# A change to a kernel

A Trainium2 kernel in raw Bass. Each change is traced through the code before it is run; then its result is given, and at the end why.

## The inputs

From the reference program:

~~~python
kernel_name = 'mk_conv_attn_hybrid_d4_conv_nhwc768_r4_392624'
~~~

The reference program's inputs, by name, type and shape:

~~~text
x: float32 [8, 32, 32, 192]
L0_conv_Wqkv: float32 [192, 576]
L0_conv_bqkv: float32 [576]
L0_conv_Wproj: float32 [192, 192]
L0_conv_bproj: float32 [192]
L0_conv_rel_pos_h: float32 [64, 16]
L0_conv_rel_pos_w: float32 [64, 16]
L1_conv_qkv_w: float32 [144, 48]
L1_conv_proj_w: float32 [192, 192]
L1_conv_proj_b: float32 [192]
L2_attn_w_qkv: float32 [192, 576]
L2_attn_w_proj: float32 [192, 192]
L2_attn_b_proj: float32 [192]
L2_ffn_Wd: float32 [16, 192]
L2_ffn_Wg: float32 [4, 16]
L2_ffn_We: float32 [4, 16, 16]
L2_ffn_be: float32 [4, 16]
L2_ffn_Wu: float32 [192, 16]
L2_ffn_gamma: float32 [192]
L3_attn_Wq: float32 [192, 192]
L3_attn_Wk: float32 [192, 192]
L3_attn_Wv: float32 [192, 192]
L3_attn_Wp: float32 [192, 192]
L3_attn_bp: float32 [192]
L3_attn_tvk: float32 [30, 16]
L3_attn_thk: float32 [30, 16]
L3_attn_tvv: float32 [30, 16]
L3_attn_thv: float32 [30, 16]
L3_ffn_gate_w: float32 [192, 6]
L3_ffn_gate_b: float32 [6]
L3_ffn_w1: float32 [6, 192, 768]
L3_ffn_b1: float32 [6, 768]
L3_ffn_w2: float32 [6, 768, 192]
L3_ffn_b2: float32 [6, 192]
~~~

## The kernel

This version passes the check below. Parts that the changes do not touch are left out, as marked.

~~~python
from contextlib import ExitStack
import numpy as np
import concourse.bass as bass
from concourse import mybir
F32 = mybir.dt.float32
BF16 = mybir.dt.bfloat16
U32, I32 = mybir.dt.uint32, mybir.dt.int32
ALU = mybir.AluOpType
ACT = mybir.ActivationFunctionType
AX = mybir.AxisListType.X
B, HW, C = 8, 1024, 192
NH, D = 12, 16
P = 128
# ... lines 14 to 17 left out
class Stage:
# ... lines 19 to 25 left out
    def sb(self, name, shape, dt=F32):
        return self.ctx.enter_context(self.nc.sbuf_tensor(f"{self.name}_{name}", shape, dt))
    def ps(self, name, shape, dt=F32):
        return self.ctx.enter_context(self.nc.psum_tensor(f"{self.name}_{name}", shape, dt))
    def sem(self, name):
        self.sems.append(self.nc.alloc_semaphore(name=f"{self.name}_{name}"))
# ... lines 32 to 38 left out
def bc(ap, axis, n):
    shape = list(ap.shape)
    shape.insert(axis, n)
    return ap.unsqueeze(axis).broadcast_to(shape)
class Norm:
    def __init__(self, st, kind, eps, X, ident, gavg, J, bank, filled, emptied, rows=CG, early=False):
        self.early = early
        self.kind, self.eps, self.X, self.ident, self.gavg = kind, eps, X, ident, gavg
        self.J, self.bank, self.filled, self.emptied = J, bank, filled, emptied
# ... lines 48 to 126 left out
        def step(ins, n):
            ins.then_inc(self.s_chain, 1)
            dve.wait_ge(self.s_chain, CH * b + n)
# ... lines 130 to 159 left out
def project_flat(nc, X, flat, cst, Wqkv):
    J, NB = 4 + 2 * T, 6
    COLS = ((0, 2 * C), (2 * C, 3 * C))
    with Stage(nc, "flat") as st:
# ... lines 164 to 170 left out
        rows = [st.sb(f"rows{i}", [P, 4, 3 * C]) for i in range(2)]
        s_w = st.sem("weights_loaded")
        s_ones = st.sem("ones_ready")
        s_st = [st.sem(f"rows{i}_stored") for i in range(2)]
        block = st.block()
        @block.sync
        def _(sp):
            sp.dma_start(w[:, :, :], Wqkv).then_inc(s_w, 16)
            with sp.Fori(0, B) as b:
                for i in range(2):
                    for e in range(2):
                        sp.wait_ge(emptied[e], J // 2 * b + 2 + 4 * (i + 1))
                    for c in range(3):
                        sp.dma_start(flat[c, b, 512 * i:512 * i + 512, :].rearrange("(t p) c -> p t c", p=P),
                                     rows[i][:, :, c * C:(c + 1) * C]).then_inc(s_st[i], 16)
# ... lines 186 to 206 left out
        def empty(eng, which, copy, b):
            for t in range(T):
# ... lines 209 to 213 left out
                copy(rows[t // 4][:, t % 4, c0:c1], bank(n)[:, 0:c1 - c0]).then_inc(emptied[which], 1)
# ... lines 215 to 226 left out
        one = [(a, 32 * a, 1, 32) if axis == 0 else (a, a, 32, 32) for a in range(32)]
        cuts = [(a, a + 4) for a in range(0, 32, 4)]
    elif axis == 0:
        one = [(32 - a, 1 + 31 * a, 1, 31) for a in range(33)]
        cuts = [(0, 3)] + [(a, min(a + 4, 33)) for a in range(3, 33, 4)]
    else:
        one = [(30 - c, 1 + c, 31, 33) for c in range(31)]
# ... lines 234 to 244 left out
def relative_terms(nc, kind, scr, w):
# ... lines 246 to 250 left out
    NG = G * NI
# ... lines 252 to 254 left out
    J, NB, NU = len(jobs), 8, 2
    with Stage(nc, f"{kind}R") as st:
# ... lines 257 to 303 left out
        def _(pool):
            first, rows, cols = (0, 32, 32) if kind == "L0" else (1, 33, 31)
            for gr in range(B // NI):
# ... lines 307 to 311 left out
                nc.gpsimd.tensor_copy(qC[u][:, :, first:HW].rearrange("p g (c a) -> p g c a", c=cols),
                                      qT[u][:, :, first:HW].rearrange("p g (a c) -> p g c a", a=rows)).then_inc(s_qc, 1)
# ... lines 314 to 359 left out
        def turned(buf, tok0, step, cnt, runs):
# ... lines 361 to 369 left out
def project_heads(nc, kind, X, VH, scr, cst, w):
# ... lines 371 to 373 left out
    NB = 6
    with Stage(nc, f"{kind}A") as st:
# ... lines 376 to 477 left out
        def empty(eng, which, b, last):
# ... lines 479 to 484 left out
            for n in range(NQ + which, J, 2):
# ... lines 486 to 515 left out
                if kind == "L3" and which == 1 and n == NV + 1:
                    eng.wait_ge(emptied[0], J // 2 * b + NV // 2 + 1)
                    v0 = VH[0:1, bass.ds(b * NH, NH), 0, :]
                    nc.vector.tensor_tensor(v0, v0, bc(firstv[:, 0, :], 1, NH), ALU.add).then_inc(s_fv, 1)
                    eng.wait_ge(s_fv, 2 * b + 1)
                    nc.vector.tensor_tensor(v0, v0, bc(firstv[:, 1, :], 1, NH), ALU.add).then_inc(s_fv, 1)
# ... lines 522 to 547 left out
def attend(nc, kind, VH, scr, cst):
# ... lines 549 to 556 left out
    NU, HQ, NPT, NR = NBUF, 512, 6, 3
# ... lines 558 to 560 left out
    HALF = (0, 64)
    with Stage(nc, f"{kind}B") as st:
# ... lines 563 to 576 left out
        R = st.ps("R", [P, 2 * NR, HQ])
# ... lines 578 to 606 left out
        def pos(eng, s, v):
            if not isinstance(v, int) or v > 0:
                eng.wait_ge(s, v)
# ... lines 610 to 618 left out
        def ahead(H, u, i, n, N=NU):
# ... lines 620 to 751 left out
                def step(ins, s, n):
                    ins.then_inc(s, 1)
                    pool.wait_ge(s, 4 * H + n)
                    pool.sem_inc(s_passed, 1)
# ... lines 756 to 787 left out
        def _(pe):
            pe.wait_ge(s_oh, 1)
            pe.wait_ge(s_one, 1)
            def max_scores(pair, H, u, t):
# ... lines 792 to 794 left out
                for h in range(2):
                    rows = slice(HALF[h], HALF[h] + 64)
# ... lines 797 to 799 left out
            def scores(u, j, kp, f):
                pair = score_pair(u, j)
                for part, (n, side) in enumerate(((64, 0), (64, 0), (64, 0), (MH, 1))):
                    for h in range(2):
                        rows = slice(HALF[h], HALF[h] + n)
# ... lines 805 to 807 left out
            def max_rows(H, u, bank):
# ... lines 809 to 811 left out
                nc.tensor.transpose(O[0:T, bank, 0:P], nmax[:, u % 2, :], cst["ident"][:, :]).then_inc(s_mt, 1)
# ... lines 813 to 904 left out
        def _(dve):
# ... lines 906 to 913 left out
            def normalise(H, bank):
# ... lines 915 to 920 left out
                nc.vector.tensor_tensor(ON[bank][:, :, :].rearrange("p (f q) d -> p f q d", f=2), o[:, :, :, 0:D],
                                        den.to_broadcast([P, 2, 4, D]), ALU.mult).then_inc(s_on, 1)
# ... lines 923 to 941 left out
def project_out(nc, name, X, source, Wp, bp, cst):
    with Stage(nc, name) as st:
        J, NB = 4 + T, 6
# ... lines 945 to 973 left out
        def _(pool):
            pool.wait_ge(s_w, 32)
            with pool.Fori(0, B) as b:
                xb = X[:, bass.ds(b * T, T), :]
                nc.gpsimd.tensor_tensor(xb, xb, bc(bias[:, :], 1, T), ALU.add).then_inc(s_b, 1)
# ... lines 979 to 991 left out
                            mm = nc.tensor.transpose(ring[0:CG, n, q * P:(q + 1) * P], src, cst["ident"][:, :])
# ... lines 993 to 1016 left out
        def _(dve):
            with dve.Fori(0, B) as b:
# ... lines 1019 to 1022 left out
                for t in range(T):
                    dve.wait_ge(filled, J * b + 4 + t + 1)
                    xt = X[:, b * T + t, :]
                    nc.vector.tensor_tensor(xt, xt, ring[:, (4 + t) % NB, 0:C], ALU.add).then_inc(s_add, 1)
def project_dilated(nc, X, planes, cst, Wqkv):
    MT = 3
    J, NB = 4 + 2 * MT * 2, 6
# ... lines 1030 to 1078 left out
def attend_dilated(nc, planes, y, cst):
# ... lines 1080 to 1083 left out
    HQ = 512
    ROWS = 16
    GR = 32 * R3
    with Stage(nc, "L1B") as st:
# ... lines 1088 to 1092 left out
        part = [st.sb(f"av{i}", [P, R3, HQ]) for i in range(2)]
# ... lines 1094 to 1108 left out
        Y = st.ps("Y", [P, 512])
# ... lines 1110 to 1129 left out
        s_y = st.sem("unit_normalised")
        s_out = [st.sem(f"unit_stored{i}") for i in range(2)]
        block = st.block()
        def pos(eng, s, v):
            if v > 0:
                eng.wait_ge(s, v)
# ... lines 1136 to 1143 left out
        def _(sp):
# ... lines 1145 to 1151 left out
            def store(U):
                sp.wait_ge(s_y, U + 1)
# ... lines 1154 to 1218 left out
                    mm = nc.tensor.matmul(Y[:, :], cst["ident"][:, :], acc[U % 2][:, c, :], start=(c == 0), stop=(c == R3 - 1))
# ... lines 1220 to 1224 left out
                    mm = nc.tensor.transpose(YT[:, t * P:(t + 1) * P], Ysb[U % 2][:, t, :], cst["ident"][:, :])
# ... lines 1226 to 1256 left out
        def _(act):
# ... lines 1258 to 1277 left out
            def copy_sums(U):
                act.wait_ge(s_id, U + 1)
                pos(act, s_ty, U - 1)
                nc.scalar.copy(Ysb[U % 2][:, :, :], Y[:, :].rearrange("k (p t) -> k t p", t=4)).then_inc(s_ye, 1)
# ... lines 1282 to 1300 left out
        def _(dve):
# ... lines 1302 to 1306 left out
            def step(ins):
                count[0] += 1
                ins.then_inc(s_ch, 1)
                dve.wait_ge(s_ch, count[0])
            def shift(U):
# ... lines 1312 to 1315 left out
                nc.vector.tensor_tensor(E_[U % 2][:, :, :, :], sc.rearrange("p (t k l) -> p t k l", t=4, k=KK),
                                        bc(mx[:, :, :], 2, KK), ALU.subtract).then_inc(s_sub, 1)
# ... lines 1318 to 1340 left out
            def normalise(U):
                dve.wait_ge(s_ty, U + 1)
                pos(dve, s_out[U % 2], 16 * (U // 2))
                nc.vector.tensor_tensor(yst[U % 2][:, :, :, :].rearrange("p l t d -> p t l d"),
                                        YT[:, :].rearrange("p (t l d) -> p t l d", t=4, l=PL),
                                        sm[U % 3][:, :, :].to_broadcast([P, 4, PL, D]), ALU.mult).then_inc(s_y, 1)
# ... lines 1347 to 1363 left out
def landmark_scores(nc, X, QT, BKall, K2, T3, cst, w):
    J, NB = 4 + 8 + T, 4
    with Stage(nc, "L2A") as st:
# ... lines 1367 to 1408 left out
        s_ev = st.sem("pool_sum_wait_passed")
# ... lines 1410 to 1419 left out
        def _(pool):
            pool.wait_ge(s_w, NW)
            with pool.Fori(0, B) as b:
# ... lines 1423 to 1425 left out
                pool.sem_inc(s_ev, 1)
                nc.gpsimd.tensor_tensor(xb, xb, V[:, :, :], ALU.add).then_inc(s_pool, 1)
                pool.wait_ge(s_pool, 2 * b + 1)
                pool.sem_inc(s_ev, 1)
                nc.gpsimd.tensor_tensor(xb, xb, bc(bias[:, :], 1, T), ALU.add).then_inc(s_pool, 1)
# ... lines 1431 to 1470 left out
                            mm = nc.tensor.transpose(TR[:, q, :], k3[:, t * P:(t + 1) * P], cst["ident"][0:CG, 0:CG])
# ... lines 1472 to 1526 left out
        def _(dve):
# ... lines 1528 to 1530 left out
            def image(b, last):
# ... lines 1532 to 1546 left out
                nc.vector.tensor_tensor(E2[:, :, :], SX[:, 0:G, 0:CG], bc(other[:, :], 1, G), ALU.add).then_inc(s_a2, 1)
# ... lines 1548 to 1572 left out
def landmark_inverse(nc, K2, T3, M2, cst):
    NC_, GC, ITER = 4, NGRP // 4, 6
    with Stage(nc, "L2B") as st:
# ... lines 1576 to 1600 left out
                    mm = nc.tensor.transpose(ps[:, 0, c, g * CG:(g + 1) * CG], K2[:, c * GC + g, :], cst["ident"][0:CG, 0:CG])
# ... lines 1602 to 1659 left out
        def _(dve):
# ... lines 1661 to 1668 left out
            with dve.Fori(0, ITER) as it:
                for e, p in enumerate((0, 2, 3)):
                    for c in range(NC_):
                        dve.wait_ge(s_pe, it * 24 + PRE + 4 * p + c + 1)
                        nc.vector.scalar_tensor_tensor(out=chunk(A, c), in0=out(p, c), scalar=-1.0,
                                                       in1=bc(eyes[:, e, :], 1, GC), op0=ALU.mult, op1=ALU.add).then_inc(s_d, 1)
def landmark_outputs(nc, X, QT, BKall, M2, cst, Wp):
    J = 20
    with Stage(nc, "L2C") as st:
        ring = st.ps("ring", [P, 8, 512])
        q2 = st.sb("q2", [CG, G, HW])
        B2, Ms = st.sb("B2", [CG, G, CG]), st.sb("Ms", [CG, G, CG])
# ... lines 1681 to 1752 left out
        def _(dve):
            with dve.Fori(0, B) as b:
                for n in range(4):
# ... lines 1756 to 1759 left out
                    nc.vector.tensor_tensor(E_[:, n, :].rearrange("p (h l) -> p h l", l=LM), s,
                                            mx[:, n, :].to_broadcast([P, 24, LM]), ALU.subtract).then_inc(s_sub, 1)
                for n in range(4):
# ... lines 1763 to 1768 left out
                    nc.vector.tensor_tensor(e, e, sm[:, n, :].to_broadcast([P, 24, LM]), ALU.mult).then_inc(s_k1, 1)
# ... lines 1770 to 1772 left out
                for t in range(T):
                    dve.wait_ge(filled, J * b + 12 + t + 1)
                    xt = X[:, b * T + t, :]
                    nc.vector.tensor_tensor(xt, xt, ring[:, (12 + t) % 8, 0:C], ALU.add).then_inc(s_add, 1)
def low_rank_experts(nc, X, cst, w):
    R, NE, J = 16, 4, 4
    RP = 32
    LW = NE + NE * R
    with Stage(nc, "L2F") as st:
# ... lines 1782 to 1809 left out
        s_o = st.sem("out_product")
# ... lines 1811 to 1819 left out
        def _(pe):
            pe.wait_ge(s_w, 96)
            pe.wait_ge(s_pre, 1)
            with pe.Fori(0, B) as b:
# ... lines 1824 to 1832 left out
                    mm = nc.tensor.transpose(HT[0:RP, t // 4, t % 4 * P:(t % 4 + 1) * P], hs[:, t, :], cst["ident"][:, :])
# ... lines 1834 to 1842 left out
                    mm = nc.tensor.transpose(HT[0:RP, t // 4, t % 4 * P:(t % 4 + 1) * P], full[:, t, :], cst["ident"][:, :])
# ... lines 1844 to 1846 left out
                for t in range(T):
                    if t >= 4:
                        pe.wait_ge(s_add, T * b + t - 3)
                    nc.tensor.matmul(ring[:, t % 4, 0:C], fT[:, t * P:(t + 1) * P], wu[:, :], start=True, stop=True).then_inc(s_o, 1)
        @block.scalar
        def _(act):
            norm.act_std(nc, act, 0)
            def image(b, last):
                norm.act(nc, act, b)
                act.wait_ge(s_h, b + 1)
                nc.scalar.activation(hs[:, :, 0:R], L[:, 0, 0:T * R].rearrange("p (t r) -> p t r", t=T), ACT.Gelu).then_inc(s_g, 1)
# ... lines 1858 to 1869 left out
        def _(dve):
# ... lines 1871 to 1879 left out
            def image(b, last):
                def step(ins, n):
                    ins.then_inc(s_ch, 1)
                    dve.wait_ge(s_ch, 9 * b + n)
# ... lines 1884 to 1895 left out
                V.tensor_tensor(e_[:, :, :], lo, mx[:, :].to_broadcast([P, T, NE]), ALU.subtract).then_inc(s_sh, 1)
# ... lines 1897 to 1908 left out
                V.tensor_reduce(cb[:, :, :], pr[:, :, :].rearrange("p t (e r) -> p t r e", e=NE), AX, ALU.add).then_inc(s_ls, 1)
# ... lines 1910 to 1915 left out
                for t in range(T):
                    dve.wait_ge(s_o, T * b + t + 1)
                    xt = X[:, b * T + t, :]
                    V.tensor_tensor(xt, xt, ring[:, t % 4, 0:C], ALU.add).then_inc(s_add, 1)
# ... lines 1920 to 1922 left out
def relative_outputs(nc, X, scr, cst, w):
    ROWS, COLS, K3, TILES = 33, 31, 3, 4
# ... lines 1925 to 1927 left out
    RB, XB, WB = 2, 3, 3
    with Stage(nc, "L3C") as st:
# ... lines 1930 to 1939 left out
        sums = [st.sb(f"sums{i}", [P, NH, HW]) for i in range(2)]
# ... lines 1941 to 1958 left out
        def pos(eng, s, v):
            if v > 0:
                eng.wait_ge(s, v)
# ... lines 1962 to 1964 left out
        def _(sp):
# ... lines 1966 to 1968 left out
            def load_reciprocals(b):
                for c in range(TILES):
                    h = b * NH + K3 * c
                    sp.dma_start(inv[32 * c:32 * c + D, :, :], bc(scr["rden"][h:h + K3, :], 0, D)).then_inc(s_il, 16)
# ... lines 1973 to 1992 left out
        def _(pool):
            nc.gpsimd.memset(inv[:, :, :], 1.0).then_inc(s_one, 1)
            pool.wait_ge(s_w, 80)
            for b in range(B):
                xb = X[:, b * T:(b + 1) * T, :]
                nc.gpsimd.tensor_tensor(xb, xb, bc(bias[:, :], 1, T), ALU.add).then_inc(s_b, 1)
        @block.tensor
        def _(pe):
# ... lines 2001 to 2032 left out
            def outputs(b):
                for t in range(T):
                    n = T * b + t
                    pe.wait_ge(s_nm, 2 * b + t // 4 + 1)
                    pos(pe, s_oa, n - WB + 1)
                    for k in range(K3):
                        mm = nc.tensor.matmul(out_bank[:, n % WB, 0:C], oT[b % 2][:, k, t * P:(t + 1) * P], wp[:, k, :],
# ... lines 2040 to 2048 left out
        def _(act):
            for b in range(B):
                pos(act, s_of, T * (b - 1))
                for g, (y0, y1) in enumerate(BY_ROW):
# ... lines 2053 to 2058 left out
        def _(dve):
# ... lines 2060 to 2065 left out
            def add_outputs(b):
                dve.wait_ge(s_b, b + 1)
                for t in range(T):
                    n = T * b + t
                    dve.wait_ge(s_of, n + 1)
                    xt = X[:, b * T + t, :]
                    nc.vector.tensor_tensor(xt, xt, out_bank[:, n % WB, 0:C], ALU.add).then_inc(s_oa, 1)
            def add_columns(b):
                dve.wait_ge(s_rc, NY * (b + 1))
                o = oT[b % 2]
                for g, (x0, x1) in enumerate(BY_COL):
                    n = NX * b + g
                    first = int(g == 0)
                    run = ROWS * (x1 - x0)
# ... lines 2080 to 2084 left out
                    nc.vector.tensor_tensor(dst, dst, src[:, :, 0:run].rearrange("p k (x y) -> p k x y", y=ROWS),
# ... lines 2086 to 2088 left out
                dve.wait_ge(s_il, 16 * TILES * (b + 1))
                for f in range(2):
                    half = oT[b % 2][:, :, 512 * f:512 * f + 512]
                    nc.vector.tensor_tensor(half, half, inv[:, :, 512 * f:512 * f + 512], ALU.mult).then_inc(s_nm, 1)
            for b in range(B):
                if b >= 1:
                    add_outputs(b - 1)
# ... lines 2096 to 2102 stand in the diff
def experts(nc, X, cst, w, scr):
    NE, F = 6, 768
    FM = F // P
    NG, NB = len(ROUTES), 4
    NT = [route_tiles(n) for _, n in ROUTES]
    FIRST = [sum(NT[:g]) for g in range(NG + 1)]
# ... lines 2109 to 2117 stand in the diff
        TRP = st.ps("TRP", [P, 512])
        RT = st.ps("RT", [P, 512])
        GP = [OUT[:, 0, :], OUT[:, 1, :], TRP[:, :]]
        XN = st.sb("xn", [P, B * T, C])
# ... lines 2122 to 2147 stand in the diff
        s_ch = st.sem("vector_step")
        s_aggr = st.sem("mean_var_ready")
        s_std = st.sem("std_ready")
        s_tok = st.sem("normalised")
        s_tp = st.sem("normalised_transposed")
        s_cp = [st.sem("transpose_copied_scalar"), st.sem("transpose_copied_vector")]
        s_gp = st.sem("gate_product")
# ... lines 2155 to 2163 left out
        s_xl = [st.sem(f"rows_loaded{i}") for i in range(NB)]
        s_tr = st.sem("rows_transposed")
        s_xt = st.sem("rows_transpose_copied")
        s_hid = st.sem("hidden_product")
        s_gelu = st.sem("hidden_ready")
        s_o = st.sem("out_product")
        s_ev = st.sem("out_copied")
        s_y = [st.sem(f"out_stored{i}") for i in range(NB)]
# ... lines 2172 to 2174 left out
        def pos(eng, s, v):
            if v > 0:
                eng.wait_ge(s, v)
        def group_of(i):
            return max(g for g in range(NG) if FIRST[g] <= i)
        @block.sync
        def _(sp):
            for dst, src in ((gw[:, :, :], w["gate_w"].rearrange("(k c) n -> c k n", k=G)), (gb[:, :], w["gate_b"].broadcast_to([P, NE])),
                             (rank[:, :], cst["rank"]), (below[:, :], cst["below"]), (before[:, :], cst["before"]),
                             (thr[:, :], cst["thresholds"]), (upto[:, :, :], cst["upto"]), (iota[:, :], cst["iota"])):
                sp.dma_start(dst, src).then_inc(s_w, 16)
# ... lines 2186 to 2202 stand in the diff
                    sp.wait_ge(s_rt, g + 1)
                pos(sp, s_ev, i - NB + 1)
                e = sp.value_load(EID[g][0:1, i - FIRST[g]:i - FIRST[g] + 1], min_val=0, max_val=NE - 1)
                sp.dma_start(WB[i % NB][:, :], w["w"][bass.ds(e, 1), :, :].rearrange("o p n -> (o p) n")).then_inc(s_wl[i % NB], 16)
# ... lines 2207 to 2214 stand in the diff
                if i + 1 < TILES:
                    load_rows(i + 1)
                load_weights(i)
                if i >= NB:
                    store(i - NB)
            for i in range(TILES - NB, TILES):
                store(i)
        @block.gpsimd
        def _(pool):
            nc.gpsimd.memset(ones[:, :], 1.0)
# ... lines 2225 to 2231 stand in the diff
                                                     XN[:, t, :], None).then_inc(s_sc[g], 16)
            for g, (b0, n) in enumerate(ROUTES):
                for q in range(NB):
                    pool.wait_ge(s_y[q], 16 * len([i for i in range(FIRST[g + 1]) if i % NB == q]))
                pos(pool, s_cb, 2 * b0)
                for t in range(b0 * T, (b0 + n) * T):
                    for k, dst in enumerate((XN[:, t, :], Y2[:, t - b0 * T, :])):
                        nc.gpsimd.indirect_dma_start(dst, None, scr[f"outs{g}"],
                                                     bass.IndirectOffsetOnAxis(POS[k][:, t:t + 1], 0)).then_inc(s_gat[t // 4], 16)
        @block.tensor
        def _(pe):
            pe.wait_ge(s_w, 128)
            pe.wait_ge(s_set, 1)
            def normalised(b):
# ... lines 2246 to 2248 left out
                for n in range(4):
                    k, half = n // 2, n % 2
                    for q in range(4):
                        mm = nc.tensor.transpose(H[0:CG, n, q * P:(q + 1) * P], XN[:, b * T + half * 4 + q, k * CG:(k + 1) * CG],
                                                 cst["ident"][:, :])
                    mm.then_inc(s_tp, 1)
            def gates(b):
# ... lines 2256 to 2258 left out
                for t in range(T):
                    c = ((b - ROUTES[g][0]) * T + t) * NE
                    for k in range(G):
                        mm = nc.tensor.matmul(GP[g][:, c:c + NE], xnT[b % 2][:, k, t * P:(t + 1) * P], gw[:, k, :],
                                              start=(k == 0), stop=(k == 1))
                mm.then_inc(s_gp, 1)
            def ranks(g):
# ... lines 2266 to 2268 left out
                for e in range(NE):
                    mm = nc.tensor.matmul(RT[0:n, CNT + e:CNT + e + 1], M[:, 0:n, e], ones[:, 0:1], start=True, stop=True)
                mm.then_inc(s_ct, 1)
                pe.wait_ge(s_u, g + 1)
                nc.tensor.matmul(RT[:, 0:(n + 1) * NE], ones[0:n, :], U[0:n, 0:n + 1, :].rearrange("p t e -> p (t e)"),
                                 start=True, stop=False, skip_group_check=True)
                nc.tensor.matmul(RT[:, 0:n * NE], below[:, :], M[:, 0:n, :].rearrange("p t e -> p (t e)"),
                                 start=False, stop=True, skip_group_check=True).then_inc(s_rk, 1)
            def turn(i):
# ... lines 2278 to 2299 stand in the diff
            def outs(i):
# ... lines 2301 to 2310 stand in the diff
            for b in range(B):
                if b + 1 < B:
                    normalised(b + 1)
                gates(b)
                if b - 1 in ends:
                    ranks(ends.index(b - 1))
            ranks(NG - 1)
# ... lines 2318 to 2320 left out
            for i in range(TILES):
# ... lines 2322 to 2325 left out
                outs(i)
        @block.scalar
        def _(act):
# ... lines 2329 to 2339 left out
            ends = [b0 + n - 1 for b0, n in ROUTES]
            std(0)
            std(1)
            for b in range(B):
                if b + 2 < B:
                    std(b + 2)
                copies(b)
                if b - 1 in ends:
# ... lines 2348 to 2361 stand in the diff
            dve.wait_ge(s_w, 128)
            dve.wait_ge(s_set, 1)
            VE = nc.vector
            count = [0]
            def step(ins):
                count[0] += 1
                ins.then_inc(s_ch, 1)
                dve.wait_ge(s_ch, count[0])
            def stats(b):
                for t in range(T):
                    i = VE.bn_stats(st6[b % 2][:, t, :], X[:, b * T + t, :])
                step(i)
                for t in range(T):
                    i = VE.bn_aggr(mv[b % 2][:, t, :], st6[b % 2][:, t, :])
                step(i)
                VE.tensor_scalar(rstd[b % 2][:, :], mv[b % 2][:, :, 1], LN_EPS, None, ALU.add).then_inc(s_aggr, 1)
            def normalise(b):
                dve.wait_ge(s_std, b + 1)
                step(VE.reciprocal(rstd[b % 2][:, :], rstd[b % 2][:, :]))
                for t in range(T):
                    i = VE.tensor_scalar(XN[:, b * T + t, :], X[:, b * T + t, :], mv[b % 2][:, t, 0:1], rstd[b % 2][:, t:t + 1],
                                         ALU.subtract, ALU.mult)
                i.then_inc(s_tok, 1)
            def copies(b):
                for n in (1, 3):
                    dve.wait_ge(s_tp, 4 * b + n + 1)
                    VE.tensor_copy(xnT[b % 2][:, n // 2, 512:HW], H[0:CG, n, :]).then_inc(s_cp[1], 1)
            def top(oh, src, m, n):
                step(VE.tensor_reduce(m, src, AX, ALU.max))
                step(VE.tensor_tensor(oh, src, m.to_broadcast([P, n, NE]), ALU.is_ge))
                step(VE.tensor_tensor(oh, oh, bc(rank[:, :], 1, n), ALU.mult))
                step(VE.tensor_reduce(pm[:, 0:n], oh, AX, ALU.max))
                step(VE.tensor_tensor(oh, oh, pm[:, 0:n].to_broadcast([P, n, NE]), ALU.is_equal))
            def route(g):
                b0, images = ROUTES[g]
                n, t0, nt = T * images, T * b0, NT[g]
                s, o1, o2, both, v, c = (x[:, 0:n, :] for x in (S, oh1, oh2, M, V, tmp))
                dve.wait_ge(s_gp, b0 + images)
                step(VE.tensor_tensor(s, GP[g][:, 0:n * NE].rearrange("p (t e) -> p t e", t=n), bc(gb[:, :], 1, n), ALU.add))
                top(o1, s, m1[:, 0:n], n)
                step(VE.scalar_tensor_tensor(out=s, in0=o1, scalar=-1e30, in1=s, op0=ALU.mult, op1=ALU.add))
                top(o2, s, m2[:, 0:n], n)
                VE.tensor_tensor(e_[:, 0:n], m2[:, 0:n], m1[:, 0:n], ALU.subtract).then_inc(s_df, 1)
                VE.tensor_tensor(both, o1, o2, ALU.add).then_inc(s_m, 1)
                dve.wait_ge(s_ex, g + 1)
                w1g, w2g = gate[0][:, t0:t0 + n], gate[1][:, t0:t0 + n]
                step(VE.tensor_scalar(w1g, e_[:, 0:n], 1.0, None, ALU.add))
                step(VE.reciprocal(w1g, w1g))
                VE.tensor_tensor(w2g, e_[:, 0:n], w1g, ALU.mult)
                dve.wait_ge(s_ct, g + 1)
# ... lines 2412 to 2418 stand in the diff
                step(VE.tensor_tensor(BS[:, :], IN[:, :], TL[:, :], ALU.subtract))
                step(VE.scalar_tensor_tensor(out=v, in0=bc(BS[:, :], 1, n), scalar=float(TILE),
                                             in1=RT[:, 0:n * NE].rearrange("p (t e) -> p t e", t=n), op0=ALU.mult, op1=ALU.add))
                for k, o in enumerate((o1, o2)):
                    step(VE.tensor_tensor(c, o, v, ALU.mult))
                    step(VE.tensor_reduce(pf[:, 0:n], c, AX, ALU.add))
                    VE.tensor_copy(POS[k][:, t0:t0 + n], pf[:, 0:n])
                step(VE.tensor_tensor(e5[:, 0:nt, :], iota[:, 0:nt].to_broadcast([P, nt, NE - 1]), bc(IN[:, 0:NE - 1], 1, nt), ALU.is_ge))
                step(VE.tensor_reduce(ef[:, 0:nt], e5[:, 0:nt, :], AX, ALU.add))
                VE.tensor_copy(EID[g][:, :], ef[:, 0:nt]).then_inc(s_rt, 1)
            def combine(j):
                dve.wait_ge(s_gat[j], 128)
                g = max(g for g in range(NG) if 2 * ROUTES[g][0] <= j)
                for t in range(4 * j, 4 * j + 4):
                    i = VE.scalar_tensor_tensor(out=X[:, t, :], in0=XN[:, t, :], scalar=gate[0][:, t:t + 1], in1=X[:, t, :],
                                                op0=ALU.mult, op1=ALU.add)
                step(i)
                for t in range(4 * j, 4 * j + 4):
                    i = VE.scalar_tensor_tensor(out=X[:, t, :], in0=Y2[:, t - T * ROUTES[g][0], :], scalar=gate[1][:, t:t + 1],
                                                in1=X[:, t, :], op0=ALU.mult, op1=ALU.add)
                i.then_inc(s_cb, 1)
            ends = [b0 + n - 1 for b0, n in ROUTES]
# ... lines 2441 to 2447 left out
                    normalise(b + 1)
                copies(b)
                if b - 1 in ends:
                    route(ends.index(b - 1))
            route(NG - 1)
            when = {}
# ... lines 2454 to 2465 stand in the diff
                if i + 2 < TILES:
# ... lines 2467 to 2474 stand in the diff
                combine(j)
INPUTS = {}
def build(nc, w, out):
    with ExitStack() as ctx:
        X = ctx.enter_context(nc.sbuf_tensor("X", [P, B * T, C], F32))
        ident = ctx.enter_context(nc.sbuf_tensor("ident", [P, P], F32))
        gavg = ctx.enter_context(nc.sbuf_tensor("gavg", [CG, CG], F32))
        cst = {"ident": ident, "gavg": gavg}
        for k in ("marksL0", "marksL3", "tailL0", "tailL3", "gatherL0", "planesum", "close", "spread", "block64", "block1", "blockneg", "eyes", "rank", "routed", "below", "before", "thresholds", "upto", "iota"):
# ... lines 2484 to 2486 left out
        with nc.Block() as block:
            @block.sync
            def _(sp):
# ... lines 2490 to 2492 left out
                sp.dma_start(ident[:, :], w["ident"]).then_inc(s_in, 16)
# ... lines 2494 to 2497 left out
        def part(prefix):
            return {k[len(prefix):]: v for k, v in w.items() if k.startswith(prefix)}
        scr = {"q": dram("scr_q", [HEADS, D, HW]), "k": dram("scr_k", [HEADS, D, HW]),
               "rel0": dram("scr_rel0", [HEADS // 3, 99, HW]), "rel1": dram("scr_rel1", [HEADS // 3, 96, HW])}
# ... lines 2502 to 2506 left out
        with nc.sbuf_tensor("VH0", [P, HEADS, T, D], F32) as VH:
            project_flat(nc, X, scr["flat"], cst, w["L0_Wqkv"])
            project_heads(nc, "L0", X, VH, scr, cst, part("L0_"))
            relative_terms(nc, "L0", scr, part("L0_"))
# ... lines 2511 to 2517 left out
        with ExitStack() as held:
            QT = held.enter_context(nc.sbuf_tensor("L2_QT", [CG, NGRP, HW], F32))
            BK, K2, T3, M2 = (held.enter_context(nc.sbuf_tensor(f"L2_{n}", [CG, NGRP, CG], F32)) for n in ("BK", "K2", "T3", "M2"))
            landmark_scores(nc, X, QT, BK, K2, T3, cst, part("L2_"))
            landmark_inverse(nc, K2, T3, M2, cst)
            landmark_outputs(nc, X, QT, BK, M2, cst, w["L2_Wproj"])
        low_rank_experts(nc, X, cst, part("L2F_"))
        scr["sumsL3"] = dram("scr_sumsL3", [HEADS, P, HW])
        scr["den"], scr["rden"] = dram("scr_den", [2, HEADS, HW]), dram("scr_rden", [HEADS, HW])
        with nc.sbuf_tensor("VH3", [P, HEADS, T, D], F32) as VH:
            project_heads(nc, "L3", X, VH, scr, cst, part("L3_"))
            relative_terms(nc, "L3", scr, part("L3_"))
            attend(nc, "L3", VH, scr, cst)
        relative_outputs(nc, X, scr, cst, part("L3_"))
        for g, (_, n) in enumerate(ROUTES):
            scr[f"rows{g}"] = dram(f"scr_rows{g}", [TILE * route_tiles(n), C])
            scr[f"outs{g}"] = dram(f"scr_outs{g}", [TILE * route_tiles(n), C])
        experts(nc, X, cst, part("L3F_"), scr)
# ... lines 2536 to 2542 left out
def constants():
    c = {"ident": np.eye(P, dtype=np.float32)}
    g = np.arange(CG) // 6
    c["gavg"] = ((g[:, None] == g[None, :]) / 6.0).astype(np.float32)
    m = np.arange(HW)
    k = np.arange(32)[:, None]
    key = T * (m % P) + m // P
    mine = np.concatenate([8 * np.arange(4)[:, None] + first + np.arange(4)[None, :] for first in (0, 4)]).reshape(32, 1)
    c["marksL0"] = key_marks(key // 32 == 31 - k, key % 32 == 31 - mine, (16, 0))
    row, col = np.where(m > 0, (m - 1) // 31, -1), np.where(m > 0, (m - 1) % 31, -1)
    c["marksL3"] = key_marks(np.concatenate([col == np.arange(31)[:, None], row[None, :] == 16]), row == np.arange(33)[:, None], (0, 17))
    c["tailL0"] = np.zeros((P, T, 16), np.float32)
    c["tailL0"][:, :, 0] = 1
    c["gatherL0"] = np.kron(np.eye(2, dtype=np.float32), np.tile(np.eye(32, 17, dtype=np.float32), (2, 1)))
    side = np.where(m < 512, 0, 16)
    own = (row - side == np.arange(17)[:, None]) & (row >= 0)
    cols = (col == np.arange(30)[:, None])
    every = np.ones((1, HW), bool)
    c["tailL3"] = np.ascontiguousarray(np.concatenate([cols, every, own]).astype(np.float32).T.reshape(T, P, 48).transpose(1, 0, 2))
    ch = np.arange(P) // D
    three = np.arange(3)
    c["planesum"] = (ch[:, None, None] * 1 + 8 * three[None, :, None] == np.arange(32)[None, None, :]).astype(np.float32)
    slot = np.where(np.arange(96) % 32 < 24, np.arange(96) // 32 * 24 + np.arange(96) % 32, -1)
    c["close"] = (slot[:, None] == np.arange(72)[None, :]).astype(np.float32)
    c["spread"] = (np.arange(96)[:, None, None] % 32 == 8 * three[None, :, None] + ch[None, None, :]).astype(np.float32)
    hd = np.arange(CG) // LM
    same = (hd[:, None] == hd[None, :]).astype(np.float32)
    c["block1"], c["block64"], c["blockneg"] = same, same / (HW // LM), (1 - same) * np.float32(-1e30)
    c["eyes"] = np.stack([k * np.eye(CG, dtype=np.float32) for k in (7, 15, 13)], 1)
    c["rank"] = np.tile(np.arange(6, 0, -1, dtype=np.float32), (P, 1))
# ... lines 2573 to 2579 stand in the diff
    return c
def key_marks(both, own, first):
    half = [np.concatenate([both[:, 512 * h:512 * h + 512], own[first[h]:first[h] + 16, 512 * h:512 * h + 512],
                            np.zeros((D, 512), bool)]) for h in range(2)]
    return np.concatenate(half).astype(np.float32)
def row_values(rows):
    o = np.zeros((2, 64, 34, 32), np.float32)
    o[:, :D, :, :D] = np.eye(D, dtype=np.float32)[:, None, :]
    for h in range(2):
        idx = np.clip(16 * h + np.arange(17)[:, None] - np.arange(33)[None, :], -14, 14) + 15
        o[h, 47:64, :33, :D] = rows[idx]
        o[h, 47:64, 33, :D] = rows[0]
    return o.reshape(P, 34, 32)
def column_values(rows):
    idx = np.clip(np.arange(31)[:, None] - np.arange(31)[None, :], -14, 14) + 15
    idx = np.concatenate([idx, np.zeros((31, 1), int)], 1)
    o, last = (np.zeros((2, 64, 32, 32), np.float32) for _ in range(2))
    o[:, 16:46, :, :D], last[:, 16:46, :, :D] = rows[idx[0:30]], rows[idx[30]]
    o[0, 47:64, :, :D], o[1, 46, :, :D] = rows[idx[30]], rows[idx[30]]
    return o.reshape(P, 32, 32), last.reshape(P, 32, 32)
def head_table(rows):
    o = np.zeros((6, D, 2, len(rows), 3), np.float32)
    for h in range(6):
        o[h, :, h // 3, :, h % 3] = rows.T
    return o.reshape(CG, 2, -1)
def layouts(i):
    o = {"x": i["x"].reshape(B, HW, C)}
    e = np.arange(3 * D)
    order = (e % D) * 3 + e // D
    cols = np.stack([h * 3 * D + order[c::3] for c in range(3) for h in range(NH)]).reshape(-1)
    wqkv = np.zeros((CG + 1, G, 3 * C), np.float32)
# ... lines 2611 to 2615 left out
    w1 = np.zeros((2, 48, 2, 144), np.float32)
# ... lines 2617 to 2621 left out
    o["L2F_Wd"], o["L2F_Wu"], o["L2F_gamma"] = i["L2_ffn_Wd"].T, np.concatenate([i["L2_ffn_Wu"].T, np.zeros((16, C), np.float32)]), i["L2_ffn_gamma"].reshape(1, C)
    wge = np.zeros((32, 68), np.float32)
# ... lines 2624 to 2634 left out
    for a, (n, width) in enumerate((("tvk", 33), ("thk", 31))):
        idx = np.concatenate([np.clip(np.arange(2 * width - 1) - (width - 1), -14, 14) + 15, np.zeros(width, int)])
# ... lines 2637 to 2639 left out
    wp = np.zeros((4, 32, 3, C), np.float32)
# ... lines 2641 to 2663 left out
~~~

## The check

Each version is built for the chip and then run in the instruction-level simulator with its race detector on. The run must end, and the outputs must be finite and agree with the reference within bounds. A version can fail by a data race, a semaphore race, a deadlock, NaN or inf, wrong values, a read of memory that it has not written, or a refusal by the build. The simulator fills memory that was never written with NaN and refuses most reads of bytes that still belong to an earlier tile.

## Change 1, to the kernel above

~~~diff
--- before.py
+++ after.py
@@ -2096,7 +2096,7 @@
                 add_columns(b)
                 normalise(b)
             add_outputs(B - 1)
-TILE = 256
+TILE = P
 ROUTES = ((0, 2), (2, 4), (6, 2))
 def route_tiles(images):
     return (2 * HW * images + 6 * (TILE - 1)) // TILE
@@ -2109,9 +2109,9 @@
     TILES = FIRST[-1]
     MAXT = T * max(n for _, n in ROUTES)
     W1B, W2, B1, B2, WW = F, F + F // 2, F + F // 2 + FM * C, F + F // 2 + FM * C + FM, F + F // 2 + FM * C + FM + C
-    HB, HC = (0, 0, 2, 1, 1, 3), (0, TILE, 0, 0, TILE, 0)
+    HB, HC = (0, 0, 0, 1, 1, 1), (0, TILE, 2 * TILE, 0, TILE, 2 * TILE)
     CNT = 400
-    ROWS = 8
+    ROWS = 4
     with Stage(nc, "L3F") as st:
         H = st.ps("H", [P, 4, 512])
         OUT = st.ps("OUT", [P, 2, 512])
@@ -2122,26 +2122,26 @@
         Y2 = st.sb("second_rows", [P, MAXT, C])
         turned = [st.sb(f"turned{i}", [P, G, HW]) for i in range(2)]
         xnT = [x[0:CG, :, :] for x in turned]
-        xg = [turned[0][:, i // 2, 512 * (i % 2):512 * (i % 2) + 512].rearrange("p (h c) -> p h c", h=2) for i in range(NB)]
-        xgT = [turned[1][:, 0, 512 * i:512 * i + 512].rearrange("p (a n) -> p a n", a=2) for i in range(2)]
+        xg = [turned[0][:, 0, 256 * i:256 * i + 256] for i in range(NB)]
+        xgT = [turned[1][:, 0, 256 * i:256 * i + 256].rearrange("p (a n) -> p a n", a=2) for i in range(2)]
         st6, mv = [st.sb(f"st6{i}", [P, T, 6]) for i in range(2)], [st.sb(f"mv{i}", [P, T, 2]) for i in range(2)]
         rstd = [st.sb(f"rstd{i}", [P, T]) for i in range(2)]
         gw, gb = st.sb("gate_w", [CG, G, NE]), st.sb("gate_b", [P, NE])
         rank = st.sb("rank", [P, NE])
         below, ones = st.sb("below", [P, P]), st.sb("ones", [P, P])
         before = st.sb("before", [32, 33])
-        thr, upto, iota = st.sb("thresholds", [P, 16]), st.sb("upto", [P, NE, NE]), st.sb("iota", [P, max(NT)])
+        thr, upto, iota = st.sb("thresholds", [P, 32]), st.sb("upto", [P, NE, NE]), st.sb("iota", [P, max(NT)])
         S, oh1, oh2, M, V, tmp = (st.sb(n, [P, MAXT, NE]) for n in ("S", "first", "second", "both", "slots", "chosen"))
         m1, m2, pm, e_, pf = (st.sb(n, [P, MAXT]) for n in ("m1", "m2", "pm", "e", "slot"))
         U = st.sb("counts_before", [MAXT, MAXT + 1, NE])
-        c16, q66, e5 = st.sb("over", [P, NE, 16]), st.sb("tiles_upto", [P, NE, NE]), st.sb("past", [P, max(NT), NE - 1])
+        c16, q66, e5 = st.sb("over", [P, NE, 32]), st.sb("tiles_upto", [P, NE, NE]), st.sb("past", [P, max(NT), NE - 1])
         TL, IN, BS, ef = st.sb("tiles", [P, NE]), st.sb("tile_ends", [P, NE]), st.sb("tile_starts", [P, NE]), st.sb("expert", [P, max(NT)])
         gate = [st.sb(f"gate{k}", [P, B * T]) for k in range(2)]
         POS = [st.sb(f"position{k}", [P, B * T], U32) for k in range(2)]
         EID = [st.sb(f"expert_of_tile{g}", [P, NT[g]], I32) for g in range(NG)]
         WB = [st.sb(f"weights{i}", [P, WW]) for i in range(NB)]
         hm = [st.sb(f"hidden{i}", [P, FM, TILE]) for i in range(2)]
-        Y = [st.sb(f"y{i}", [P, 2, C]) for i in range(NB)]
+        Y = [st.sb(f"y{i}", [P, C]) for i in range(NB)]
         s_w = st.sem("constants_loaded")
         s_set = st.sem("ones_and_zeros_set")
         s_zf = [st.sem(f"rows_zeroed{g}") for g in range(NG)]
@@ -2186,17 +2186,17 @@
             sp.wait_ge(s_set, 1)
             for g in range(NG):
                 dst = scr[f"rows{g}"].rearrange("(p r) c -> p (r c)", p=P)
-                for r in range(0, 2 * NT[g], ROWS):
-                    n = min(ROWS, 2 * NT[g] - r) * C
+                for r in range(0, NT[g], ROWS):
+                    n = min(ROWS, NT[g] - r) * C
                     sp.dma_start(dst[:, r * C:r * C + n], hm[0][:, :, :].rearrange("p m n -> p (m n)")[:, 0:n]).then_inc(s_zf[g], 16)
             def load_rows(i):
                 g = group_of(i)
                 if i == FIRST[g]:
                     sp.wait_ge(s_sc[g], 32 * T * ROUTES[g][1])
                 pos(sp, s_tr, i - NB + 1)
-                src = scr[f"rows{g}"][TILE * (i - FIRST[g]):TILE * (i - FIRST[g] + 1), :].rearrange("(p h) c -> p h c", h=2)
-                sp.dma_start(xg[i % NB][:, :, 0:C], src).then_inc(s_xl[i % NB], 16)
-                sp.dma_start(xg[i % NB][:, :, C:2 * P], src[:, :, P:C]).then_inc(s_xl[i % NB], 16)
+                src = scr[f"rows{g}"][TILE * (i - FIRST[g]):TILE * (i - FIRST[g] + 1), :]
+                sp.dma_start(xg[i % NB][:, 0:C], src).then_inc(s_xl[i % NB], 16)
+                sp.dma_start(xg[i % NB][:, C:2 * P], src[:, P:C]).then_inc(s_xl[i % NB], 16)
             def load_weights(i):
                 g = group_of(i)
                 if i == FIRST[g]:
@@ -2207,8 +2207,8 @@
             def store(i):
                 g = group_of(i)
                 sp.wait_ge(s_ev, i + 1)
-                dst = scr[f"outs{g}"][TILE * (i - FIRST[g]):TILE * (i - FIRST[g] + 1), :].rearrange("(p h) c -> p h c", h=2)
-                sp.dma_start(dst, Y[i % NB][:, :, :]).then_inc(s_y[i % NB], 16)
+                dst = scr[f"outs{g}"][TILE * (i - FIRST[g]):TILE * (i - FIRST[g] + 1), :]
+                sp.dma_start(dst, Y[i % NB][:, :]).then_inc(s_y[i % NB], 16)
             sp.wait_ge(s_gp, B)
             load_rows(0)
             for i in range(TILES):
@@ -2225,7 +2225,7 @@
             nc.gpsimd.memset(hm[0][:, :, :], 0.0).then_inc(s_set, 1)
             for g, (b0, n) in enumerate(ROUTES):
                 pool.wait_ge(s_rt, g + 1)
-                pool.wait_ge(s_zf[g], 16 * -(-2 * NT[g] // ROWS))
+                pool.wait_ge(s_zf[g], 16 * -(-NT[g] // ROWS))
                 for t in range(b0 * T, (b0 + n) * T):
                     for k in range(2):
                         nc.gpsimd.indirect_dma_start(scr[f"rows{g}"], bass.IndirectOffsetOnAxis(POS[k][:, t:t + 1], 0),
@@ -2278,22 +2278,22 @@
                 pe.wait_ge(s_xl[i % NB], 32 * (i // NB + 1))
                 pos(pe, s_xt, i)
                 for part in range(2):
-                    for h in range(2):
-                        mm = nc.tensor.transpose(TRP[:, part * TILE + h * P:part * TILE + (h + 1) * P],
-                                                 xg[i % NB][:, h, part * P:(part + 1) * P], cst["ident"][:, :])
+                    mm = nc.tensor.transpose(TRP[:, part * P:(part + 1) * P], xg[i % NB][:, part * P:(part + 1) * P],
+                                             cst["ident"][:, :])
                 mm.then_inc(s_tr, 1)
             def hidden(i):
                 pe.wait_ge(s_wl[i % NB], 16 * (i // NB + 1))
                 pe.wait_ge(s_xt, i + 1)
-                pos(pe, s_gelu, FM * i)
+                pos(pe, s_gelu, FM * (i - 1))
+                b0 = 2 * (i % 2)
                 wb, xt = WB[i % NB], xgT[i % 2]
                 for m in range(FM):
-                    nc.tensor.matmul(H[:, HB[m], HC[m]:HC[m] + TILE], wb[:, m * P:(m + 1) * P], xt[:, 0, :],
+                    nc.tensor.matmul(H[:, b0 + HB[m], HC[m]:HC[m] + TILE], wb[:, m * P:(m + 1) * P], xt[:, 0, :],
                                      start=(HC[m] == 0), stop=False, skip_group_check=True)
                 for m in range(FM // 2):
                     for half in range(2):
                         rows, o = slice(64 * half, 64 * half + 64), m + 3 * half
-                        mm = nc.tensor.matmul(H[:, HB[o], HC[o]:HC[o] + TILE], wb[rows, W1B + m * P:W1B + (m + 1) * P], xt[rows, 1, :],
+                        mm = nc.tensor.matmul(H[:, b0 + HB[o], HC[o]:HC[o] + TILE], wb[rows, W1B + m * P:W1B + (m + 1) * P], xt[rows, 1, :],
                                               start=False, stop=True, skip_group_check=True)
                     if m >= 1:
                         mm.then_inc(s_hid, 1)
@@ -2301,10 +2301,9 @@
                 pe.wait_ge(s_gelu, FM * (i + 1))
                 pos(pe, s_ev, i - 1)
                 wb = WB[i % NB]
-                for h in range(2):
-                    for m in range(FM):
-                        mm = nc.tensor.matmul(OUT[:, i % 2, h * C:(h + 1) * C], hm[i % 2][:, m, h * P:(h + 1) * P],
-                                              wb[:, W2 + m * C:W2 + (m + 1) * C], start=(m == 0), stop=(m == FM - 1))
+                for m in range(FM):
+                    mm = nc.tensor.matmul(OUT[:, i % 2, 0:C], hm[i % 2][:, m, :], wb[:, W2 + m * C:W2 + (m + 1) * C],
+                                          start=(m == 0), stop=(m == FM - 1))
                 mm.then_inc(s_o, 1)
             ends = [b0 + n - 1 for b0, n in ROUTES]
             normalised(0)
@@ -2348,14 +2347,12 @@
                     weigh(ends.index(b - 1))
             weigh(NG - 1)
             for g in range(NG):
-                act.wait_ge(s_zf[g], 16 * -(-2 * NT[g] // ROWS))
+                act.wait_ge(s_zf[g], 16 * -(-NT[g] // ROWS))
             for i in range(TILES):
-                for j, ms in enumerate(((0, 1, 3, 4), (2, 5))):
-                    act.wait_ge(s_hid, 2 * i + j + 1)
-                    if j == 0:
-                        pos(act, s_o, i - 1)
-                    for m in ms:
-                        nc.scalar.activation(hm[i % 2][:, m, :], H[:, HB[m], HC[m]:HC[m] + TILE], ACT.Gelu,
+                act.wait_ge(s_hid, 2 * i + 2)
+                pos(act, s_o, i - 1)
+                for m in range(FM):
+                    nc.scalar.activation(hm[i % 2][:, m, :], H[:, 2 * (i % 2) + HB[m], HC[m]:HC[m] + TILE], ACT.Gelu,
                                              bias=WB[i % NB][:, B1 + m:B1 + m + 1]).then_inc(s_gelu, 1)
         @block.vector
         def _(dve):
@@ -2412,7 +2409,7 @@
                 VE.tensor_tensor(U[0:n, 0:n + 1, :], bc(RT[0:n, CNT:CNT + NE], 1, n + 1), before[0:n, 0:n + 1].to_broadcast([n, n + 1, NE]),
                                  ALU.mult).then_inc(s_u, 1)
                 dve.wait_ge(s_rk, g + 1)
-                step(VE.tensor_tensor(c16[:, :, :], RT[:, n * NE:(n + 1) * NE].to_broadcast([P, NE, 16]), bc(thr[:, :], 1, NE), ALU.is_gt))
+                step(VE.tensor_tensor(c16[:, :, :], RT[:, n * NE:(n + 1) * NE].to_broadcast([P, NE, 32]), bc(thr[:, :], 1, NE), ALU.is_gt))
                 step(VE.tensor_reduce(TL[:, :], c16[:, :, :], AX, ALU.add))
                 step(VE.tensor_tensor(q66[:, :, :], bc(TL[:, :], 1, NE), upto[:, :, :], ALU.mult))
                 step(VE.tensor_reduce(IN[:, :], q66[:, :, :], AX, ALU.add))
@@ -2454,12 +2451,12 @@
             for g in range(NG - 1):
                 b0, n = ROUTES[g]
                 for q in range(2 * n):
-                    when.setdefault(FIRST[g + 1] + 6 + 5 * q // 4 + q, []).append(2 * b0 + q)
+                    when.setdefault(FIRST[g + 1] + 12 + 9 * q // 2, []).append(2 * b0 + q)
             left = [j for i in sorted(when) if i >= TILES for j in when[i]] + list(range(2 * ROUTES[-1][0], 2 * B))
             def copy_rows(i):
                 dve.wait_ge(s_tr, i + 1)
                 pos(dve, s_hid, 2 * (i - 1))
-                VE.tensor_copy(xgT[i % 2], TRP[:, :].rearrange("p (a n) -> p a n", a=2)).then_inc(s_xt, 1)
+                VE.tensor_copy(xgT[i % 2], TRP[:, 0:2 * P].rearrange("p (a n) -> p a n", a=2)).then_inc(s_xt, 1)
             copy_rows(0)
             copy_rows(1)
             for i in range(TILES):
@@ -2467,8 +2464,7 @@
                     copy_rows(i + 2)
                 dve.wait_ge(s_o, i + 1)
                 pos(dve, s_y[i % NB], 16 * (i // NB))
-                VE.tensor_tensor(Y[i % NB][:, :, :], OUT[:, i % 2, 0:2 * C].rearrange("p (h c) -> p h c", h=2),
-                                 bc(WB[i % NB][:, B2:B2 + C], 1, 2), ALU.add).then_inc(s_ev, 1)
+                VE.tensor_tensor(Y[i % NB][:, :], OUT[:, i % 2, 0:C], WB[i % NB][:, B2:B2 + C], ALU.add).then_inc(s_ev, 1)
                 for j in when.get(i, []):
                     combine(j)
             for j in left:
@@ -2573,7 +2569,7 @@
     tok = np.arange(T)[None, :] * P + np.arange(P)[:, None]
     c["below"] = np.triu(np.ones((P, P), np.float32), 1)
     c["before"] = np.triu(np.ones((32, 33), np.float32), 1)
-    c["thresholds"] = np.tile(TILE * np.arange(16, dtype=np.float32), (P, 1))
+    c["thresholds"] = np.tile(TILE * np.arange(32, dtype=np.float32), (P, 1))
     c["upto"] = np.tile(np.tril(np.ones((6, 6), np.float32)), (P, 1, 1))
     c["iota"] = np.tile(np.arange(max(route_tiles(n) for _, n in ROUTES), dtype=np.float32), (P, 1))
     c["routed"] = (tok >= 5).astype(np.float32)
~~~

### Trace

1. Hunks in order.
 - `TILE = P` (256 to 128): sets `route_tiles`, DRAM shapes `rows{g}`/`outs{g}`, `NT`, `FIRST`, `TILES`.
 - `HB, HC`, `ROWS = 4`: placement in the four banks of `H`; zero-fill chunk.
 - `xg`, `xgT`: views into `turned`; `thr`, `c16` widen to 32; `hm`, `Y` shrink.
 - SP: zero fill, `load_rows`, `store` lose the `h` axis. Pool: count of `s_zf`.
 - PE: `turn` has two transposes, `hidden` uses `b0` and a looser `s_gelu` wait, `outs` loses `h`.
 - ACT: one `s_hid` wait per tile, banks `2 * (i % 2) + HB[m]`.
 - DVE: 32 thresholds, schedule `when`, `copy_rows`, the `Y` add. Constants: thresholds of width 32.

2. Tile counts. For 2 images: (4096 + 762)//128 = 37; for 4: (8192 + 762)//128 = 69. So `NT` = 37, 69, 37, `FIRST` = 0, 37, 106, 143. Is 69 enough? Each expert wastes at most 127 rows, so the sum of ceilings is at most floor((8192 + 6*127)/128) = 69. Positions `BS*128 + rank` stay inside 128*NT rows.

3. Do 32 thresholds count all tiles? An expert gets at most 4096 rows of group 1; k with 128k < 4096 gives 32, k = 0..31. `thr` is [P, 32], the constant `np.arange(32)` tiled to (P, 32), and `c16` is [P, NE, 32]. All three agree. `iota` is max(NT) = 69 in the constant and the tile, and `e5` and `ef` are sized by it. `EID` counts the five ends not beyond i, so it lies in 0..5, inside `max_val=NE - 1`.

4. Zero fill. `(p r) c -> p (r c)` with p = 128 gives r = NT. Chunk 4*192 = 768 floats; `hm[0]` flattened is 6*128 = 768, so the slice fits. Group 0: r = 0, 4, .., 36, ten DMAs, the last with n = 1 row. Group 1: eighteen, last n = 1. Waits `16 * -(-NT[g] // ROWS)` = 160, 288, 160, which are the full totals. ACT waits for the same totals before the first write to `hm[0]`, so the zero source is not overwritten.

5. `xg` and `xgT`. Four views of 256 floats fill `turned[0][:, 0, 0:1024]`, two fill `turned[1][:, 0, 0:512]`; no overlap. Is partition 96..127, outside `xnT`, read unwritten? `xg[..][:, 0:C]` gets 192 columns and `[:, C:2 * P]` gets 64 columns from `src[:, P:C]`, both on 128 partitions, so all 256 columns exist. Each gives 16 to `s_xl`, and PE waits `32 * (i // NB + 1)`, both DMAs in full. The next pair on that semaphore is issued only after `s_tr`, which follows that wait. The Trainium skill warns that two DMAs in flight on one semaphore can satisfy a partial count; here the wait is for their whole sum. Earlier readers of `turned` are the gates; `sp.wait_ge(s_gp, B)` closes that for the first load.

6. `turn`: part 0 goes to TRP columns 0:128, part 1 to 128:256, both inside one bank. `copy_rows` reads `TRP[:, 0:2 * P]` as [P, 2, 128], equal to `xgT`'s shape. `pos(pe, s_xt, i)` keeps tile i off TRP until tile i-1 is copied. `copy_rows(i)` waits `s_hid` 2*(i-1): hidden(i-2), the last reader of `xgT[i % 2]`, has finished. Part 1 rows 0:64 and 64:128 both hold features 128..191, as the half-row matmuls need.

7. `H` accumulation. Tile 0, b0 = 0: m = 0 has start at bank 0 column 0; m = 1, 2 at columns 128, 256 without start find cleared bits and overwrite; m = 3 starts bank 1; m = 4, 5 follow. Does a later start erase a partial sum? Starts come at m = 0 and m = 3 only, before any other write to their bank in that tile. The half-row products then add. The Trainium skill's page on PSUM states this rule: the first matmul clears the bits of the bank, and a flagless one overwrites where clear and adds where set.
 Row tiles: half 0 writes o = 0, 1, 2, all bank b0; half 1 writes o = 3, 4, 5, all bank b0+1. Could two row tiles meet in one bank, which that page calls a collision? They never share a bank. The preceding full-height m = 5 in bank b0+1 occupies the rows half 1 uses.

8. The loosened wait. `pos(pe, s_gelu, FM * (i - 1))`: at i = 2 it asks 6, all of tile 0's activations, the last readers of banks 0, 1. At i = 1 it asks nothing and writes banks 2, 3. Who last touched those? The copies out of `normalised(7)`; `gates(7)` reads the `xnT` so produced, earlier on PE. The wait lines at 2256-2258 are left out, but the order belongs to the unchanged phase. At i = 142: 846 = 6*141, tiles 0..140. ACT on tile 141 reads banks 2, 3 while PE fills 0, 1: different banks.

9. ACT. `s_hid` rises at m = 1 and m = 2, two per tile, so `2 * i + 2` means tile i is fully accumulated; the removed wait `2 * i + 1` is implied. `pos(act, s_o, i - 1)`: outs(i-2) has read `hm[i % 2]`. The bias read from WB follows PE's `s_wl` wait through `s_hid`. PE reaches outs(i) at `s_gelu` 6(i+1); ACT needs hidden(i) and outs(i-2), both earlier on PE. No cycle arises from the new waits.

10. `outs`: [128, 128] by [128, 192] into 192 columns of bank i%2, start at m = 0 only. `pos(pe, s_ev, i - 1)` protects the bank. The DVE add takes one PSUM and one SBUF operand, all [P, 192]. `pos(dve, s_y[i % NB], 16 * (i // NB))` protects `Y`; store and DRAM slice are [128, 192]. This wait also prevents two stores sharing a semaphore in flight, so pool's counts on `s_y` are exact. WB reload waits for `s_ev` i-3, the final reader.

11. `when`. Group 0: 49, 53, 58, 62 for j = 0..3. Group 1: 118, 122, 127, 131, 136, 140, 145, 149 for j = 4..11; 145 and 149 exceed 142 and enter `left` as j = 10, 11 before 12..15. Does DVE block at i = 49? Gather 0 needs stores 0..36; SP issues store(36) in trip 40, after `load_weights(40)` needing `s_ev` 37. DVE has made 50. At i = 118, store(105) is in trip 109 needing 106, and `s_cb` 4 came at i = 62. Group 2's gather needs `s_cb` 12 and all stores; j = 10, 11 come first in `left`. All waits are reachable.

12. Space. `hm` gives back 6144 bytes per partition and `Y` 3072; `c16`, `e5`, `EID` and the small tables grow by under 2 KiB. PSUM stays at eight banks. SP now makes 143 `value_load` calls against 79; the Trainium skill does not say how registers are given out, and the printed lines show no limit reached.

13. Weighing: no step left a fault open. The riskiest new access is hidden(i) writing `H` while ACT still reads tile i-1; disjoint bank pairs and `pos(pe, s_gelu, FM * (i - 1))` close it. The residual risk lies in the omitted lines 2318-2325 and in the count of loads. The forecast is that the version passes.

Verdict before the run: it passes the check (chance of passing: 87 in 100).

### Result

The version passed the check. It also gave the right result on a Trainium2 chip.

## Why change 1 passed

A near version failed with a data race:

~~~text
PsumBankConflict: PSUM bank conflict (core 0): PE WRITE(L3F_H) and the earlier PE WRITE(L3F_H) both use PSUM bank 0, partitions 0-31, and nothing orders them: the earlier instruction is PE instruction #27633 and engine PE is only synchronized with PE instructions through #27626. PSUM collision: two Tensor Engine matmuls from different row tiles (stationary operands at SBUF partitions 0 and 64, tiling mode 64x128) write the same PSUM bank quadrant (partitions 0-127 and 0-127) without ordering. The PE array runs different row tiles of one tiling mode concurrently; on trn2 this is NRT error 1004 (PSUM_COLLISION) at 4 or more fp32 columns per matmul and silently wrong sums at 1-2 columns.
[cut]
~~~

From that version to this one:

~~~diff
--- before.py
+++ after.py
@@ -2110,5 +2110,5 @@
     MAXT = T * max(n for _, n in ROUTES)
     W1B, W2, B1, B2, WW = F, F + F // 2, F + F // 2 + FM * C, F + F // 2 + FM * C + FM, F + F // 2 + FM * C + FM + C
-    HB, HC = (0, 0, 0, 0, 1, 1), (0, TILE, 2 * TILE, 3 * TILE, 0, TILE)
+    HB, HC = (0, 0, 0, 1, 1, 1), (0, TILE, 2 * TILE, 0, TILE, 2 * TILE)
     CNT = 400
     ROWS = 4
@@ -2350,10 +2350,8 @@
                 act.wait_ge(s_zf[g], 16 * -(-NT[g] // ROWS))
             for i in range(TILES):
-                for j, ms in enumerate(((0, 1, 3, 4), (2, 5))):
-                    act.wait_ge(s_hid, 2 * i + j + 1)
-                    if j == 0:
-                        pos(act, s_o, i - 1)
-                    for m in ms:
-                        nc.scalar.activation(hm[i % 2][:, m, :], H[:, 2 * (i % 2) + HB[m], HC[m]:HC[m] + TILE], ACT.Gelu,
+                act.wait_ge(s_hid, 2 * i + 2)
+                pos(act, s_o, i - 1)
+                for m in range(FM):
+                    nc.scalar.activation(hm[i % 2][:, m, :], H[:, 2 * (i % 2) + HB[m], HC[m]:HC[m] + TILE], ACT.Gelu,
                                              bias=WB[i % NB][:, B1 + m:B1 + m + 1]).then_inc(s_gelu, 1)
         @block.vector
~~~

The easiest place to break is the half-row loop of `hidden`. Its two products use stationary rows 0–63 and 64–127 of `wb`, so they are different row tiles, and `mm.then_inc(s_hid, 1)` orders nothing between them. The rule, from the message and the PSUM and TensorE pages: row tiles of one tiling mode run concurrently and must not write one bank quadrant without ordering.

`HB = (0, 0, 0, 1, 1, 1)` keeps this. With `o = m + 3 * half`, half 0 writes o = 0, 1, 2 in bank `b0`, and half 1 writes o = 3, 4, 5 in `b0 + 1`.

The near version had `(0, 0, 0, 0, 1, 1)`. There o = 3 of half 1 shared bank `b0` with half 0. The message reports stationary operands at partitions 0 and 64 writing bank 0. The pair is o = 0 with o = 3.

The second differing hunk guards another meeting. ACT used to start on `(0, 1, 3, 4)` after the first `s_hid`, while o = 2 was still being written. With o = 0, 1, 2 in one bank that would be a PE write against an ACT read; `act.wait_ge(s_hid, 2 * i + 2)` closes it. The near version held this overlap too; the printed part of its message reports only the two row tiles, so this second fault is read from the code. In the kernel before the change o = 2 and o = 5 had banks 2 and 3 to themselves.

The trace in hindsight. The forecast was right. Step 7 decided it: it asked whether two row tiles meet in one bank and closed that with the bank split of halves 0 and 1, exactly what the near version breaks. Step 9 established that both `s_hid` increments precede ACT's reads, but did not say that the removed early start would now have ACT read bank `b0` while o = 2 is written there. Step 13 ranked the cross-tile write as riskiest; the near run points to step 7's place. Step 8 rested partly on left-out wait lines, and step 12 left the register supply open for 143 `value_load` calls; the pass settles both for this version.

To carry over. When PSUM outputs of half-height matmuls are repacked, list the bank of each output by the partition where its stationary operand starts, and check that unordered row tiles never share a bank quadrant. Then check that no other engine starts reading a bank in which a later output is still being written.
